# A change to a kernel

A Trainium2 kernel in raw Bass. Each change is traced through the code before it is run; then its result is given, and at the end why.

## The inputs

From the reference program:

~~~python
kernel_name = 'mk_adj_resnorm_d2_adj_r2_885b19'
~~~

The reference program's inputs, by name, type and shape:

~~~text
x: float32 [16, 512, 128]
adj: float32 [16, 512, 512]
L0_gnn_w_se: float32 [3, 128]
L0_gnn_b_se: float32 [3]
L0_gnn_conv1_w: float32 [128, 128, 1]
L0_gnn_bn1_g: float32 [128]
L0_gnn_bn1_b: float32 [128]
L0_gnn_bn1_m: float32 [128]
L0_gnn_bn1_v: float32 [128]
L0_gnn_conv2_w: float32 [128, 128, 17]
L0_gnn_bn2_g: float32 [128]
L0_gnn_bn2_b: float32 [128]
L0_gnn_bn2_m: float32 [128]
L0_gnn_bn2_v: float32 [128]
L0_gnn_w_msg: float32 [128, 128]
L0_gnn_b_msg: float32 [128]
L0_gnn_w_ih: float32 [384, 256]
L0_gnn_b_ih: float32 [384]
L0_gnn_w_hh: float32 [384, 128]
L0_gnn_b_hh: float32 [384]
L1_gnn_W1: float32 [5, 128, 256]
L1_gnn_b1: float32 [5, 256]
L1_gnn_W2: float32 [5, 256, 128]
L1_gnn_b2: float32 [5, 128]
L1_gnn_fusion_w: float32 [5]
~~~

## The kernel

This version passes the check below. Parts that the changes do not touch are left out, as marked.

~~~python
import itertools
import numpy as np
import concourse.bass as bass
from concourse import mybir
from contextlib import ExitStack
B, N, D = 16, 512, 128
TAPS = 17
PAD = (TAPS - 1) // 2
EPS = 1e-5
GROUPS = [list(range(25)), [0, 1, 2, 3, 4, 5, 6, 7, 8], [0, 9, 10, 11, 12, 13, 14],
          [6, 7, 8, 12, 13, 14], [3, 4, 5, 9, 10, 11]]
HID = 256
# ... lines 13 to 16 left out
PAIRS = B // 2
GSIZE = [2 * len(g) for g in GROUPS]
GOFF = [sum(GSIZE[:g]) for g in range(len(GROUPS))]
CC = sum(GSIZE)
NG = len(GROUPS)
CH = N // D
# ... lines 23 to 69 left out
    for side, rows in enumerate(dist_rows()):
# ... lines 71 to 76 left out
def gnn_kernel(nc, xT, adjT, consts, vecs, w_rows, b_rows, w_c1, w_c2, w_ih, w_hh, w_msg, b_msg,
# ... lines 78 to 84 left out
    with ctx:
        def sb(name, shape, dt=fp32):
            return ctx.enter_context(nc.sbuf_tensor(name, shape, dt))
        def sem(name):
            return ctx.enter_context(nc.semaphore(name))
# ... lines 90 to 107 left out
        gw2 = wraw[:].rearrange("p (g h o) -> p g h o", g=NG, h=2)
# ... lines 109 to 118 left out
        adj = sb("adj", [128, CH, N])
# ... lines 120 to 148 left out
        gw1 = flat2[:, 0:NG * HID].rearrange("p (g h) -> p g h", g=NG)
        x1 = sb("x1", [64, PAIRS, D])
        y_first = sb("y_first", [128, D]); base_first = sb("base_first", [128, 1]); rs_first = sb("rs_first", [128, 1])
        ac = sb("ac", [CC + NG, PAIRS, CC])
        dg = sb("dg", [CC, 4, PAIRS])
        dinv = sb("dinv", [CC, PAIRS])
        fw = sb("fw", [CC, NG]); fs = sb("fs", [CC, 4]); fe = sb("fe", [CC, NG]); wcol = sb("wcol", [CC, 1])
        gb1 = sb("gb1", [128, NG, 2])
        ring = [ctx.enter_context(nc.psum_tensor(f"ring{i}", [128, N], fp32)) for i in range(2)]
        p_outer = ctx.enter_context(nc.psum_tensor("p_outer", [128, N], fp32))
        p_middle = ctx.enter_context(nc.psum_tensor("p_middle", [128, N], fp32))
        p_r, p_z, p_gi, p_gh = [ctx.enter_context(nc.psum_tensor(n, [128, N], fp32)) for n in ("p_r", "p_z", "p_gi", "p_gh")]
        s_cst = sem("s_cst"); s_vec = sem("s_vec"); s_wc1d = sem("s_wc1d"); s_wrowd = sem("s_wrowd")
        s_brow = sem("s_brow"); s_wmsgd = sem("s_wmsgd"); s_bmsg = sem("s_bmsg"); s_w2d = [sem(f"s_w2d{i}") for i in range(3)]; s_wgd = sem("s_wgd")
        s_gd = sem("s_gd"); s_gw1d = sem("s_gw1d"); s_acd = sem("s_acd"); s_zero = sem("s_zero")
        s_prm = sem("s_prm"); s_shift = sem("s_shift"); s_f0 = sem("s_f0"); s_wsum = sem("s_wsum"); s_wtap = sem("s_wtap")
        s_w1s = sem("s_w1s"); s_whi = sem("s_whi"); s_wlo = sem("s_wlo"); s_w4l = sem("s_w4l"); s_wgs = sem("s_wgs")
        s_ac = sem("s_ac")
        s_deg = sem("s_deg"); s_dg = sem("s_dg"); s_dpow = sem("s_dpow"); s_dinv = sem("s_dinv")
        s_fw = sem("s_fw"); s_fe = sem("s_fe"); s_wcol = sem("s_wcol")
        s_x = [sem(f"s_x{p}") for p in range(4)]
        s_adj = [sem(f"s_adj{c}") for c in range(CH)]
        s_xh = sem("s_xh"); s_xl = sem("s_xl")
        s_rows = sem("s_rows"); s_rowb = sem("s_rowb"); s_ab = sem("s_ab"); s_val = sem("s_val"); s_valh = sem("s_valh")
        s_left = sem("s_left"); s_right = [sem(f"s_right{p}") for p in range(2)]
        s_c1 = sem("s_c1"); s_h1 = sem("s_h1"); s_steps = sem("s_steps"); s_f = sem("s_f")
        s_t12 = sem("s_t12"); s_t12h = sem("s_t12h"); s_t12l = sem("s_t12l"); s_t04 = sem("s_t04"); s_t04h = sem("s_t04h"); s_t04l = sem("s_t04l")
        s_t3h = sem("s_t3h"); s_t3l = sem("s_t3l")
        s_msg = sem("s_msg"); s_mt = sem("s_mt"); s_mh = sem("s_mh"); s_ml = sem("s_ml"); s_m0 = sem("s_m0")
        s_d = sem("s_d"); s_e = [sem(f"s_e{c}") for c in range(CH)]
        s_am = [sem(f"s_am{c}") for c in range(CH)]; s_amh = sem("s_amh"); s_aml = sem("s_aml")
        s_sum = [sem(f"s_stream{i}") for i in range(5)]; s_ev = sem("s_ev"); s_pq = sem("s_pq"); s_v = sem("s_v")
        s_cx = sem("s_cx"); s_w0 = sem("s_w0"); s_w2 = sem("s_w2"); s_ch = sem("s_ch"); s_cl = sem("s_cl")
        s_nmp = sem("s_nmp"); s_nh = sem("s_nh"); s_nl = sem("s_nl")
        s_gx = sem("s_gx"); s_gr = sem("s_gr"); s_gi = sem("s_gi"); s_gz = sem("s_gz")
        s_rt = sem("s_rt"); s_zt = sem("s_zt"); s_ghb = sem("s_ghb"); s_gg = sem("s_gg"); s_tt = sem("s_tt"); s_nn = sem("s_nn")
        s_ya = sem("s_ya"); s_yb = sem("s_yb"); s_y2 = sem("s_y2")
        s_t = sem("s_t"); s_yn = sem("s_yn"); s_st = sem("s_st"); s_mv = sem("s_mv"); s_scaled = sem("s_scaled"); s_base = sem("s_base"); s_rs = sem("s_rs"); s_nmr = sem("s_nmr"); s_nb = sem("s_nb"); s_grow = sem("s_grow"); s_yo = sem("s_yo")
        s_out = [sem(f"s_out{p}") for p in range(2)]
        s_spread = sem("s_spread"); s_columns = sem("s_columns"); s_combined = sem("s_combined"); s_msel = sem("s_msel")
        s_gathered = sem("s_gathered"); s_agT = sem("s_agT"); s_first = sem("s_first"); s_hid0 = sem("s_hid0"); s_hid1 = sem("s_hid1")
        s_second = sem("s_second"); s_sT = sem("s_sT"); s_back = sem("s_back"); s_ss = sem("s_ss"); s_agg2 = sem("s_agg2")
        s_o2 = sem("s_o2"); s_scattered = sem("s_scattered"); s_yfin = sem("s_yfin")
        s_fin = sem("s_fin")
        s_head_act = sem("s_head_act"); s_head_dve = sem("s_head_dve"); s_head_pool = sem("s_head_pool"); s_t0 = sem("s_t0")
# ... lines 194 to 197 left out
        LOTS = [(0, 4), (4, PAIRS - 1), (PAIRS - 1, PAIRS)]
        EARLY, LATE = (0, 1), (2,)
        def part(t, a, rows, width):
            flat = {2: lambda: t, 3: lambda: t.rearrange("p a b -> p (a b)"),
                    4: lambda: t.rearrange("p a b c -> p (a b c)")}[len(t.shape)]()
            return flat[0:rows, a:a + PAIRS * width].rearrange("p (j w) -> p j w", w=width)
        m0 = yn[:].rearrange("p c d -> p (c d)")
        diag = part(he[:], 0, CC, CC)
# ... lines 206 to 227 stand in the diff
            return LOTS[i][1] - LOTS[i][0]
        def pairs(h):
            return slice(HP * h, HP * h + HP)
        def group(g):
            return slice(GOFF[g], GOFF[g] + GSIZE[g])
# ... lines 233 to 240 stand in the diff
                pe.wait_ge(s_diag, 2)
                for h in range(2):
                    mm(BC_BANKS[h][0:CC, 0:HP * CC], cst[0:CC, C_SAME:C_SAME + CC], diag[:, pairs(h), :]).then_inc(s_spread, 1)
            def combine(self, pe, mm):
                for h in range(2):
                    pe.wait_ge(s_columns, h + 1)
                    mm(MSEL_BANKS[h][0:64, 0:HP * CC], cst[0:CC, C_SELT:C_SELT + 64], ac[0:CC, pairs(h), :]).then_inc(s_combined, 1)
            def aggregate(self, pe, mm, i):
# ... lines 249 to 288 stand in the diff
                    last = nc.tensor.transpose(TS_BANKS[i][0:CC, D * n:D * n + D], sT[:, j, :], cst[:, C_ID:C_ID + D])
# ... lines 290 to 296 stand in the diff
            def residual(self, pe, mm, i):
                mm(SC_BANKS[i][0:64, 0:D * lot_size(i)], cst[0:64, C_ID:C_ID + 64], x1[:, lot(i), :], True, False)
            def scatter(self, pe, mm, i):
                pe.wait_ge(s_o2, i + 1)
                first = i in EARLY
                mm(SC_BANKS[i][0:64, 0:D * lot_size(i)], cst[0:CC, C_SELT:C_SELT + 64], o2[:, lot(i), :], first, True).then_inc(s_scattered, 1)
        class GroupsAct:
            def degree_factors(self, act):
                act.wait_ge(s_dinv, 2); act.wait_ge(s_t3h, PAIRS); act.wait_ge(s_t3l, PAIRS)
                for j in range(PAIRS):
                    last = nc.scalar.activation(diag[:, j, :], cst[0:CC, C_ID:C_ID + CC], ACT.Identity, scale=dinv[:, j:j + 1])
                last.then_inc(s_diag, 1)
                for j in range(PAIRS):
                    last = nc.scalar.activation(ac[0:CC, j, :], ac[0:CC, j, :], ACT.Identity, scale=dinv[:, j:j + 1])
                last.then_inc(s_diag, 1)
            def combined(self, act):
                for h in range(2):
                    act.wait_ge(s_combined, h + 1)
                    nc.scalar.activation(msel[:, pairs(h), :], banked(MSEL_BANKS[h], 64, CC), ACT.Copy).then_inc(s_msel, 1)
            def channels(self, act, i):
# ... lines 317 to 340 stand in the diff
                nc.scalar.activation(o2[:, lot(i), :], banked(AGG2_BANKS[i], CC, D, lot_size(i)), ACT.Relu,
                                     scale=wcol[:, 0:1]).then_inc(s_o2, 1)
        def residual_sum(j):
            return SC_BANKS[2][0:64, 0:D] if j == PAIRS - 1 else yfin[:, j, :]
        def groups_power(pool, e):
            js = lot(e)
# ... lines 347 to 350 left out
        class GroupsDVE:
            def prepare(self, dve):
                TT, TS = nc.vector.tensor_tensor, nc.vector.tensor_scalar
                dve.wait_ge(s_fe, 1)
                nc.vector.tensor_tensor_reduce(out=fw[:], in0=fe[:], in1=cst[0:CC, C_G5:C_G5 + NG], scale=1.0, scalar=0.0,
                                               op0=ALU.mult, op1=ALU.add, accum_out=fs[:, 3:4]).then_inc(s_wcol, 1)
                nc.vector.reciprocal(fs[:, 0:1], fs[:, 2:3]).then_inc(s_wcol, 1)
                dve.wait_ge(s_wcol, 2)
                TT(wcol[:], fs[:, 3:4], fs[:, 0:1], ALU.mult).then_inc(s_wcol, 1)
            def columns(self, dve):
                for h in range(2):
# ... lines 362 to 377 stand in the diff
                    nc.vector.tensor_tensor(yfin[:, lot(i), :], banked(SC_BANKS[i], 64, D, lot_size(i)), x1[:, lot(i), :], ALU.add).then_inc(s_zz, 1)
                    dve.wait_ge(s_zz, i + 1)
                for j in range(*LOTS[i]):
                    last = nc.vector.bn_stats(gst[:, j, :], residual_sum(j))
                last.then_inc(s_gst, 1)
            def moments(self, dve, e):
                dve.wait_ge(s_gst, e + 1)
                for j in range(*LOTS[e]):
                    last = nc.vector.bn_aggr(gmv[:, j, :], gst[:, j, :])
                last.then_inc(s_gmv, 1)
            def normalise(self, dve, i):
                dve.wait_ge(s_gmv, i + 1); dve.wait_ge(s_grs, i + 1)
                for j in range(*LOTS[i]):
                    last = nc.vector.tensor_scalar(yfin[:, j, :], residual_sum(j), gmv[:, j, 0:1], grs[:, j:j + 1], ALU.subtract, ALU.mult)
                last.then_inc(s_yfin, 1)
        g_pe, g_act, g_dve = GroupsPE(), GroupsAct(), GroupsDVE()
# ... lines 394 to 433 left out
        def static(b, value):
            return isinstance(b, int) and b == value
# ... lines 436 to 441 left out
        def both(bank_, width):
            return bank_[:, 0:2 * NM].rearrange("p (b i) -> p b i", b=2)[:, :, 0:width]
        R_MSG, R_T, R_NMP = ring[1], ring[0], ring[1]
        D_ODD, D_EVEN = (p_outer, ring[0], ring[1], p_gh), (p_middle, p_outer, ring[0], ring[1])
        FIRST_MSG = p_z
        FIRST_D = (ring[0], ring[1], p_r, p_z)
        GATE = {"r": 0, "z": 1, "n": 2}
# ... lines 449 to 455 left out
        def _(sp):
            def load_adj(b, c):
                sp.dma_start(adj[:, c, :], adjT[b, D * c:D * c + D, :]).then_inc(s_adj[c], 16)
# ... lines 459 to 490 left out
            for c in range(CH):
                sp.wait_ge(s_am[c], 1)
                load_adj(1, c)
            sp.dma_start(fw[:], g_fw[:, :].to_broadcast([CC, NG])).then_inc(s_gd, 16)
            sp.dma_start(gb1[:], g_b1[:, :, :]).then_inc(s_gd, 16)
            sp.wait_ge(s_wgs, 2)
            sp.dma_start(gw2, g_w2.rearrange("g (h p) o -> p g h o", p=128)).then_inc(s_gd, 16)
            def step(b, v, n):
                if static(b, B - 1):
                    sp.wait_ge(s_cx, PAIRS)
                    sp.dma_start(gw1, g_w1.rearrange("g p h -> p g h")).then_inc(s_gw1d, 16)
# ... lines 502 to 517 left out
            for c in range(CH):
                sp.wait_ge(s_am[c], 2)
# ... lines 520 to 522 left out
            sp.dma_start(ac[CC:CC + NG, :, :], consts[0:NG, C_G5T:C_G5T + CC].unsqueeze(1).broadcast_to([NG, PAIRS, CC])).then_inc(s_bias, 16)
            sp.dma_start(ss[CC:CC + NG, :, :], g_b2.unsqueeze(1).broadcast_to([NG, PAIRS, D])).then_inc(s_bias, 16)
# ... lines 525 to 532 left out
        def _(pe):
            def mm(out_, w, x, start=True, stop=True):
                return nc.tensor.matmul(out_, w, x, start=start, stop=stop, skip_group_check=True)
# ... lines 536 to 539 left out
            def rows(v):
                for q in range(2):
                    last = mm(p_gh[64 * q:64 * q + 64, :], wrow[:], xin[:, (v + q) % 4, :])
                last.then_inc(s_rows, 1)
# ... lines 544 to 557 left out
            def stream(k, to, low, count, weights=0):
                w_h, w_l = (w0_h, w1_h, w2_h, w3_h, w4_h)[k], (w0_l, w1_l, w2_l, w3_l, w4_l)[k]
                at = (2, 0, 1, 4, 3)[k]
                groups = w_h.shape[1]
# ... lines 562 to 573 left out
            def stream_single(k, to):
                w, at = {0: (wc2[:, 0::3, :], 2), 4: (wc2[:, 2::3, :], 3)}[k]
                groups = w.shape[1]
# ... lines 577 to 579 left out
            def gate(out_, name, source, v_h, v_l, start, stop):
                cols = slice(D * GATE[name], D * GATE[name] + D)
                return mm3(out_[:], wg_h[:, source, cols], wg_l[:, source, cols], v_h, v_l, start, stop)
            def gate_high(out_, name, source, v_h, start):
                cols = slice(D * GATE[name], D * GATE[name] + D)
                mm(out_[:], wg_h[:, source, cols], v_h, start, False)
                mm(out_[:], wg_l[:, source, cols], v_h, False, False)
            def gate_low(out_, name, source, v_l, stop):
                cols = slice(D * GATE[name], D * GATE[name] + D)
# ... lines 589 to 598 left out
            def first():
                pe.wait_ge(s_wc1d, 16)
                for q in range(2):
                    pe.wait_ge(s_x[q], 16)
                    mm(ring[q][:], wc1[:], xin[:, q, :]).then_inc(s_c1, 1)
# ... lines 604 to 624 left out
                for c in range(CH):
                    pe.wait_ge(s_am[c], 1)
# ... lines 627 to 632 left out
                gate(p_gh, "n", 2, x_h[0][:], x_l[0][:], True, True).then_inc(s_gx, 1)
# ... lines 634 to 644 left out
                gate(p_r, "r", 0, c_h[:, 0, :], c_l[:, 0, :], False, True).then_inc(s_gr, 1)
                gate(p_gi, "n", 0, c_h[:, 0, :], c_l[:, 0, :], False, True).then_inc(s_gi, 1)
                gate(p_z, "z", 0, c_h[:, 0, :], c_l[:, 0, :], False, True).then_inc(s_gz, 1)
# ... lines 648 to 660 left out
            def even(b, v, n):
# ... lines 662 to 679 left out
                after(pe, s_ghb, n(0)); gate(p_gh, "n", 2, xb_h, xb_l, True, True).then_inc(s_gx, 1)
# ... lines 681 to 685 left out
                gate_low(p_r, "r", 1, n_l[:], False)
                gate(p_z, "z", 1, n_h[:], n_l[:], False, False)
                after(pe, s_tt, n(0)); gate(p_gi, "n", 1, n_h[:], n_l[:], True, False)
                after(pe, s_ch, n.pair(1)); after(pe, s_cl, n.pair(1))
                gate(p_r, "r", 0, cb_h, cb_l, False, True).then_inc(s_gr, 1)
                gate(p_gi, "n", 0, cb_h, cb_l, False, True).then_inc(s_gi, 1)
                gate(p_z, "z", 0, cb_h, cb_l, False, True).then_inc(s_gz, 1)
            def odd(b, v, n):
# ... lines 694 to 696 left out
                more = not static(b, B - 1)
                if static(b, B - 1):
                    pe.wait_ge(s_w0, PAIRS); pe.wait_ge(s_w2, PAIRS); pe.wait_ge(s_e[1], B)
                    g_pe.spread(pe, mm)
                if more:
                    for k in range(1, 3):
                        pe.wait_ge(s_x[(v + k) % 4], x_count(n, v, k))
                    after(pe, s_ghb, n(0))
                    rows(v + 1)
                    after(pe, s_xh, n(3)); after(pe, s_xl, n(3))
                    after(pe, s_w0, n.pair(0)); after(pe, s_pq, n.pair(0)); after(pe, s_e[0], n(1))
                    conv1(q, p_middle)
                    after(pe, s_w2, n.pair(0)); after(pe, s_e[1], n(1))
                    conv1(r, p_outer)
                    after(pe, s_e[3], n(1))
                    msg(q, R_MSG)
                after(pe, s_rt, n(0))
                gate(p_r, "r", 2, xb_h, xb_l, True, False)
                gate(p_r, "r", 0, cb_h, cb_l, False, False)
                after(pe, s_zt, n(0))
                gate(p_z, "z", 2, xb_h, xb_l, True, False)
                gate(p_z, "z", 0, cb_h, cb_l, False, False)
                after(pe, s_tt, n(0))
                gate(p_gi, "n", 0, cb_h, cb_l, True, False)
                if static(b, B - 1):
                    g_pe.combine(pe, mm)
                if more:
                    after(pe, s_val, n.pair(1))
                after(pe, s_ghb, n(0)); gate(p_gh, "n", 2, xb_h, xb_l, True, True).then_inc(s_gx, 1)
# ... lines 726 to 731 left out
                if static(b, B - 1):
                    pe.wait_ge(s_msel, 2)
                    pe.wait_ge(s_grow, B - 2)
                    for i in EARLY:
                        g_pe.aggregate(pe, mm, i)
                if more:
                    after(pe, s_t12h, n.pair(1))
                    after(pe, s_h1, n(3))
                    stream(1, p_outer, s_t12l, n.pair(1))
                    stream(2, p_middle, s_t12l, n.pair(1))
                after(pe, s_nh, n(1))
                gate_high(p_r, "r", 1, n_h[:], False)
                after(pe, s_nl, n(1))
                if more:
                    after(pe, s_left, n.pair(1)); after(pe, s_right[0], n.pair(1) * 96 - 80)
                    after(pe, s_ev, n.pair(1)); after(pe, s_yn, n(0)); after(pe, s_ghb, n(1))
                    dist(q, D_ODD)
                gate_low(p_r, "r", 1, n_l[:], True).then_inc(s_gr, 1)
                gate(p_gi, "n", 1, n_h[:], n_l[:], False, True).then_inc(s_gi, 1)
                gate(p_z, "z", 1, n_h[:], n_l[:], False, True).then_inc(s_gz, 1)
            def step(b, v, n):
                (odd if v % 2 else even)(b, v, n)
            first()
# ... lines 755 to 783 stand in the diff
            g_pe.scatter(pe, mm, 1)
            g_pe.scatter(pe, mm, 2)
        @block.scalar
        def _(act):
            A = nc.scalar.activation
            def x_high(v, n, k):
                after(act, s_x[(v + k) % 4], x_count(n, v, k)); after(act, s_gx, n(k - 3))
                A(x_h[(v + k) % 4][:], xin[:, (v + k) % 4, :], ACT.Copy).then_inc(s_xh, 1)
            def rows_factor(n, k):
                after(act, s_rows, n.pair(k + 1)); after(act, s_val, n.pair(k))
                A(ab, p_gh[:], ACT.Identity, bias=rowb[:, 0:1], scale=cst[:, C_ROW:C_ROW + 1]).then_inc(s_ab, 1)
            def rows_high(n, k):
                after(act, s_val, n.pair(k + 1)); after(act, s_left, n.pair(k))
                A(val_h[:], val, ACT.Copy).then_inc(s_valh, 1)
            def first_conv(n, k, slot, source):
                after(act, s_c1, n(k + 1)); after(act, s_f, n.pair(0))
                A(h1[:, slot, PAD:PAD + N], source[:], ACT.Relu, bias=prm[:, P_A1:P_A1 + 1],
                  scale=prm[:, P_S1:P_S1 + 1]).then_inc(s_h1, 1)
            def inner_high(n):
                after(act, s_t12, n.pair(1)); after(act, s_sum[1], n.pair(0)); after(act, s_sum[2], n.pair(0)); after(act, s_t12l, n.pair(0))
                A(t_h[:, 0:2], t_raw[:, 0:2], ACT.Copy).then_inc(s_t12h, 1)
            def outer_high(n):
                after(act, s_t04, n.pair(1)); after(act, s_sum[0], n.pair(0)); after(act, s_sum[4], n.pair(0)); after(act, s_t04l, n.pair(-1))
                A(t_h[:, 2:4], t_raw[:, 2:4], ACT.Copy).then_inc(s_t04h, 1)
            def middle_high(n):
                after(act, s_f, n.pair(1)); after(act, s_sum[3], n.pair(0)); after(act, s_t3l, n.pair(0))
                A(t_h[:, 4], phases(ef, 0)[:, 1], ACT.Copy).then_inc(s_t3h, 1)
            def first_sum(n, source, ev=ev):
                after(act, s_sum[1], n.pair(1)); after(act, s_pq, n.pair(0))
                A(ev, both(source, NM), ACT.Identity, bias=prm[:, P_A2:P_A2 + 1], scale=prm[:, P_NH:P_NH + 1]).then_inc(s_ev, 1)
            def msg_high(p, n, k):
                after(act, s_mt, n(k + 1)); after(act, s_nmp, n(k - 1))
                A(m_h[p][:], mt[:], ACT.Relu).then_inc(s_mh, 1)
# ... lines 817 to 819 left out
            def node_rows(n, k):
                after(act, s_t, n(k + 1)); after(act, s_yo, n(k)); after(act, s_grow, n(k))
                A(yn[:].rearrange("p c d -> p (c d)"), R_T[:], ACT.Copy).then_inc(s_yn, 1)
            def conv_out(n):
                after(act, s_cx, n.pair(1)); after(act, s_w0, n.pair(1)); after(act, s_w2, n.pair(1)); after(act, s_gz, n(0))
                A(c_h[:], cv[:, :, 0:N], ACT.Relu).then_inc(s_ch, 1)
            def neighbours(n):
                after(act, s_nmp, n(1)); after(act, s_gz, n(0))
                A(n_h[:], R_NMP[:], ACT.Copy).then_inc(s_nh, 1)
            def gate_n(n):
                after(act, s_gx, n(1)); after(act, s_tt, n(0))
                A(gg, p_gh[:], ACT.Identity, bias=prm[:, P_HB:P_HB + 1], scale=0.5).then_inc(s_ghb, 1)
            def gates(n):
                after(act, s_gr, n(1)); after(act, s_gg, n(0))
                A(rt, p_r[:], ACT.Tanh, bias=prm[:, P_RH:P_RH + 1], scale=0.5).then_inc(s_rt, 1)
                after(act, s_gz, n(1)); after(act, s_yb, n(0)); after(act, s_ya, n(0))
                A(zt, p_z[:], ACT.Tanh, bias=prm[:, P_ZH:P_ZH + 1], scale=0.5).then_inc(s_zt, 1)
            def candidate(n, k):
                after(act, s_tt, n(k + 1)); after(act, s_yb, n(k))
                A(nn, tt, ACT.Tanh, bias=vec[:, V_IN:V_IN + 1]).then_inc(s_nn, 1)
            def first():
# ... lines 841 to 855 left out
                A(ab, p_gh[:], ACT.Identity, bias=rowb[:, 0:1], scale=cst[:, C_ROW:C_ROW + 1]).then_inc(s_ab, 1)
                act.wait_ge(s_val, 1)
                A(val_h[:], val, ACT.Copy).then_inc(s_valh, 1)
                middle_high(o)
                act.wait_ge(s_mt, 1)
                A(m0, mt[:], ACT.Relu).then_inc(s_m0, 1)
                act.wait_ge(s_wsum, 2)
                A(w3_h[:], u3, ACT.Copy).then_inc(s_whi, 1)
# ... lines 864 to 867 left out
                A(w1_h[:], u1, ACT.Copy).then_inc(s_whi, 1)
                inner_high(o)
                act.wait_ge(s_wtap, 3)
                A(w2_h[:], u2, ACT.Copy).then_inc(s_whi, 1)
                act.wait_ge(s_wgd, 32)
                A(wg_h[:], wg, ACT.Copy).then_inc(s_wgs, 1)
                x_high(0, z, 2)
                x_high(0, z, 3)
                A(w0_h[:], wc2[:, 0::3, :], ACT.Copy).then_inc(s_whi, 1)
                act.wait_ge(s_mt, 2)
                A(m_h[1][:], mt[:], ACT.Relu).then_inc(s_mh, 1)
                act.wait_ge(s_prm, 6)
                first_sum(o, p_middle, ev0)
                A(w4_h[:], wc2[:, 2::3, :], ACT.Copy).then_inc(s_whi, 1)
# ... lines 882 to 888 left out
                A(fe[:], fw[:], ACT.Exp, bias=fs[:, 1:2], accum_out=fs[:, 2:3]).then_inc(s_fe, 1)
                gates(z)
            def normalise(q, n, k, pair=None, head=None):
                after(act, s_nb, n(k + 1)); after(act, s_rs, n(k + 1))
                act.wait_ge(s_out[q], dma_count(n, q, k))
                for c in range(CH):
                    rows_ = head if head is not None and c == 0 else yn[:, c, :]
                    last = A(yo[q][:, c, :], rows_, ACT.Identity, bias=nb[:, c:c + 1], scale=rs[:, c:c + 1])
                last.then_inc(s_yo, 1)
                if pair is not None:
                    node_share(q, n, k, pair)
            def node_share(q, n, k, pair):
                after(act, s_nb, n(k + 1)); after(act, s_rs, n(k + 1))
                A(x1[SLOT * q:SLOT * q + GN, pair, :], yn[0:GN, 0, :], ACT.Identity, bias=nb[0:GN, CH:CH + 1],
                  scale=rs[0:GN, CH:CH + 1]).then_inc(s_grow, 1)
# ... lines 904 to 908 left out
            def mask_high(n):
# ... lines 910 to 912 left out
                A(am_h[:], am[:], ACT.Copy).then_inc(s_amh, 1)
            def even(b, v, n):
# ... lines 915 to 921 left out
                if static(b, B - 2):
                    g_act.degree_factors(act)
# ... lines 924 to 929 left out
            def odd(b, v, n):
                more = not static(b, B - 1)
# ... lines 932 to 935 left out
                if more:
                    first_conv(n, 1, 0, p_middle)
                    first_conv(n, 2, 1, p_outer)
                    rows_high(n, 0)
                if not static(b, 1):
                    normalise(1, n, -2, pair_of(b, v, -2))
# ... lines 942 to 945 left out
                else:
                    g_act.combined(act)
# ... lines 948 to 951 left out
                if more:
                    gate_n(n)
                    middle_high(n)
                    first_sum(n, p_outer)
# ... lines 956 to 958 left out
                else:
                    act.wait_ge(s_ya, B - 1)
                    for i in EARLY:
                        g_act.channels(act, i)
                    node_share(0, n, -1, PAIRS - 1)
# ... lines 964 to 967 left out
            first()
# ... lines 969 to 978 left out
            A(rt[:, HEAD], p_r[:, HEAD], ACT.Tanh, bias=prm[:, P_RH:P_RH + 1], scale=0.5).then_inc(s_head_act, 1)
            A(rt[:, REST], p_r[:, REST], ACT.Tanh, bias=prm[:, P_RH:P_RH + 1], scale=0.5).then_inc(s_rt, 1)
            act.wait_ge(s_head_dve, V_TT); act.wait_ge(s_yb, B - 1)
            A(nn[:, HEAD], tt[:, HEAD], ACT.Tanh, bias=vec[:, V_IN:V_IN + 1]).then_inc(s_head_act, 1)
            act.wait_ge(s_gz, B); act.wait_ge(s_ya, B - 1)
            A(zt[:, HEAD], p_z[:, HEAD], ACT.Tanh, bias=prm[:, P_ZH:P_ZH + 1], scale=0.5).then_inc(s_head_act, 1)
            A(zt[:, REST], p_z[:, REST], ACT.Tanh, bias=prm[:, P_ZH:P_ZH + 1], scale=0.5).then_inc(s_zt, 1)
            g_act.hidden(act, 0)
            act.wait_ge(s_t0, 1)
            A(y_first[:], R_T[:, HEAD], ACT.Copy).then_inc(s_head_act, 1)
# ... lines 989 to 1014 stand in the diff
            TT, TS = nc.gpsimd.tensor_tensor, nc.gpsimd.tensor_scalar
            nc.gpsimd.memset(minus[:], -1.0)
            for tile, first, last in ((vscale, 1.0 + EPS, 1.0), (vshift, 4 * EPS * EPS, 4 * EPS)):
                nc.gpsimd.memset(tile[:, 0:CH], first)
                nc.gpsimd.memset(tile[:, CH:CH + 1], last)
            nc.gpsimd.memset(half[:], -0.5).then_inc(s_zero, 1)
# ... lines 1021 to 1023 left out
            nc.gpsimd.memset(ac[0:CC, :, :], 0.0).then_inc(s_zero, 1)
# ... lines 1025 to 1048 left out
            def powers(n, k):
# ... lines 1050 to 1056 left out
                after(pool, s_grow, n(k))
                TT(rs[:], base[:], cst[:, C_MH:C_MH + CH + 1], ALU.pow).then_inc(s_rs, 1)
                after(pool, s_mv, n(k + 1)); after(pool, s_rs, n(k + 1)); after(pool, s_nb, n(k))
                TT(nmr[:, 0:CH], mv[:, :, 0], rs[:, 0:CH], ALU.mult)
                TT(nmr[:, CH:CH + 1], mv[:, 0, 0:1], rs[:, CH:CH + 1], ALU.mult).then_inc(s_nmr, 1)
                after(pool, s_nmr, n(k + 1))
                TT(nb[:], nmr[:], minus[:], ALU.mult).then_inc(s_nb, 1)
            def step(b, v, n):
                if static(b, B - 2):
# ... lines 1066 to 1075 stand in the diff
                    TT(dg[:, 3, :], dg[:, 2, :], cst[0:CC, C_MH:C_MH + PAIRS], ALU.pow).then_inc(s_dpow, 1)
            batches(pool, step)
            pool.wait_ge(s_head_dve, V_MV)
            TS(base_first[:], mv[:, 0, 1:2], 1.0, 4 * EPS, ALU.mult, ALU.add).then_inc(s_head_pool, 1)
            pool.wait_ge(s_head_pool, G_BASE)
            TT(rs_first[:], base_first[:], cst[:, C_MH:C_MH + 1], ALU.pow).then_inc(s_head_pool, 1)
# ... lines 1082 to 1085 left out
        def _(dve):
# ... lines 1087 to 1090 left out
            def rows_val(n, k):
                after(dve, s_ab, n.pair(k + 1)); after(dve, s_valh, n.pair(k))
                STT(val, p_gh[:], brow[:, 0:1], ab, ALU.add, ALU.mult).then_inc(s_val, 1)
# ... lines 1094 to 1126 left out
            def mask(n, k, c):
# ... lines 1128 to 1130 left out
                TT(am[:, c, :], am[:, c, :], adj[:, c, :], ALU.mult).then_inc(s_am[c], 1)
            def gate_mid(n, k):
                after(dve, s_rt, n(k + 1)); after(dve, s_ghb, n(k + 1))
                STT(gg, rt, 1.0, gg, ALU.add, ALU.mult).then_inc(s_gg, 1)
                after(dve, s_gg, n(k + 1)); after(dve, s_gi, n(k + 1)); after(dve, s_nn, n(k))
                TT(tt, p_gi[:], gg, ALU.add).then_inc(s_tt, 1)
            def keep_share(v, n, k, spare=None, split=None):
                after(dve, s_zt, n(k + 1)); after(dve, s_y2, n(k))
# ... lines 1139 to 1152 left out
            def moments(n, k):
                for c in range(CH):
                    last = nc.vector.bn_aggr(mv[:, c, :], st[:, c, :])
                last.then_inc(s_mv, 1)
# ... lines 1157 to 1160 left out
            def second_sums(n):
# ... lines 1162 to 1164 left out
                STT(vv[:, 2], both(p_outer, NM), prm[:, P_N23:P_N23 + 1], pq[:, 0], ALU.mult, ALU.add).then_inc(s_v, 1)
# ... lines 1166 to 1170 left out
            def add_first(n):
                after(dve, s_sum[0], n.pair(1)); after(dve, s_cx, n.pair(1))
                STT(tiles(cv, 0), both(p_middle, TILE3), prm[:, P_H2:P_H2 + 1], tiles(cv, 0), ALU.mult, ALU.add).then_inc(s_w0, 1)
            def add_last(n):
                after(dve, s_sum[4], n.pair(1)); after(dve, s_cx, n.pair(1))
                STT(tiles(cv, 2), both(p_outer, TILE3), prm[:, P_S2:P_S2 + 1], tiles(cv, 2), ALU.mult, ALU.add).then_inc(s_w2, 1)
# ... lines 1177 to 1185 left out
            def first():
# ... lines 1187 to 1218 left out
                STT(tiles(cv, 0), both(p_outer, TILE3), prm[:, P_H2:P_H2 + 1], tiles(xpad[:, 0:2], 0), ALU.mult, ALU.add).then_inc(s_w0, 1)
# ... lines 1220 to 1227 left out
                STT(tiles(cv, 2), both(p_middle, TILE3), prm[:, P_S2:P_S2 + 1], tiles(xpad[:, 0:2], 2), ALU.mult, ALU.add).then_inc(s_w2, 1)
# ... lines 1229 to 1233 left out
                STT(tiles(cv, 2), both(p_outer, TILE3), prm[:, P_N23:P_N23 + 1], tiles(cv, 2), ALU.mult, ALU.add).then_inc(s_v, 1)
# ... lines 1235 to 1248 left out
                TT(ac[0:CC, :, :], ac[0:CC, :, :], cst[0:CC, C_ID:C_ID + CC].unsqueeze(1).broadcast_to([CC, PAIRS, CC]), ALU.add).then_inc(s_ac, 1)
                dve.wait_ge(s_sum[2], 1); dve.wait_ge(s_ev, 1)
                STT(pq0[:, 0], both(p_outer, NM), prm[:, P_N6:P_N6 + 1], ev0, ALU.mult, ALU.add)
                STT(pq0[:, 1], both(p_outer, NM), prm[:, P_P6:P_P6 + 1], ev0, ALU.mult, ALU.add).then_inc(s_pq, 1)
# ... lines 1253 to 1260 left out
                CP(dg[:, 0, :], p_gi[0:CC, 0:PAIRS]).then_inc(s_dg, 1)
# ... lines 1262 to 1277 left out
            def even(b, v, n):
# ... lines 1279 to 1292 left out
                moments(n, -1)
# ... lines 1294 to 1296 left out
            def odd(b, v, n):
                more = not static(b, B - 1)
# ... lines 1299 to 1303 left out
                if not more:
                    g_dve.columns(dve)
# ... lines 1306 to 1314 left out
                else:
                    g_dve.prepare(dve)
# ... lines 1317 to 1320 left out
                if not more:
                    moments(n, -1)
                neighbours_low(n)
                if more:
                    moments(n, -1)
                    middle_low(n)
                    outer_low(n)
                if more:
                    first_sums(n, p_middle)
# ... lines 1330 to 1333 left out
            first()
            batches(dve, step)
            dve.wait_ge(s_head_act, A_RT); dve.wait_ge(s_ghb, B)
            STT(gg[:, HEAD], rt[:, HEAD], 1.0, gg[:, HEAD], ALU.add, ALU.mult).then_inc(s_head_dve, 1)
            dve.wait_ge(s_head_dve, V_GG); dve.wait_ge(s_gi, B); dve.wait_ge(s_nn, B - 1)
            TT(tt[:, HEAD], p_gi[:, HEAD], gg[:, HEAD], ALU.add).then_inc(s_head_dve, 1)
            dve.wait_ge(s_rt, B)
            STT(gg[:, REST], rt[:, REST], 1.0, gg[:, REST], ALU.add, ALU.mult).then_inc(s_gg, 1)
            dve.wait_ge(s_gg, B)
            TT(tt[:, REST], p_gi[:, REST], gg[:, REST], ALU.add).then_inc(s_tt, 1)
# ... lines 1344 to 1348 left out
            TT(y2[:, HEAD], ya[:, HEAD], yb[:, HEAD], ALU.subtract).then_inc(s_head_dve, 1)
            g_dve.hidden(dve, 0)
            dve.wait_ge(s_head_act, A_YN); dve.wait_ge(s_mv, B - 1)
            nc.vector.bn_stats(st[:, 0, :], y_first[:]).then_inc(s_head_dve, 1)
            dve.wait_ge(s_head_dve, V_ST); dve.wait_ge(s_base, B - 1); dve.wait_ge(s_nmr, B - 1); dve.wait_ge(s_grow, B - 1)
            nc.vector.bn_aggr(mv[:, 0, :], st[:, 0, :]).then_inc(s_head_dve, 1)
# ... lines 1355 to 1361 stand in the diff
            dve.wait_ge(s_nn, B)
# ... lines 1363 to 1370 stand in the diff
            last.then_inc(s_st, 1)
            dve.wait_ge(s_st, B)
# ... lines 1373 to 1388 stand in the diff
    import concourse.bacc as bacc
    from concourse.bass_utils import run_bass_kernel_spmd
    a = lambda t: np.asarray(t)
    c = np.ascontiguousarray
    b_ih, b_hh = a(L0_gnn_b_ih).reshape(3, D), a(L0_gnn_b_hh).reshape(3, D)
    vecs = c(np.stack([a(L0_gnn_bn1_g), a(L0_gnn_bn1_b), a(L0_gnn_bn1_m), a(L0_gnn_bn1_v),
# ... lines 1395 to 1398 left out
    for side, rows in enumerate(dist_rows()):
        for r, (k, _, _, _) in enumerate(rows):
# ... lines 1401 to 1405 left out
    arrays = {
        "xT": c(a(x).transpose(0, 2, 1)), "adjT": c(a(adj).transpose(0, 2, 1)), "consts": constants(),
# ... lines 1408 to 1411 left out
        "g_w1": a(L1_gnn_W1), "g_b1": c(a(L1_gnn_b1).reshape(NG, 2, D).transpose(2, 0, 1)),
        "g_w2": a(L1_gnn_W2), "g_b2": a(L1_gnn_b2), "g_fw": a(L1_gnn_fusion_w).reshape(1, NG),
# ... lines 1414 to 1420 left out
~~~

## The check

Each version is built for the chip and then run in the instruction-level simulator with its race detector on. The run must end, and the outputs must be finite and agree with the reference within bounds. A version can fail by a data race, a semaphore race, a deadlock, NaN or inf, wrong values, a read of memory that it has not written, or a refusal by the build. The simulator fills memory that was never written with NaN and refuses most reads of bytes that still belong to an earlier tile.

## Change 1, to the kernel above

~~~diff
--- before.py
+++ after.py
@@ -206,22 +206,22 @@
         msel = part(he[:], PAIRS * CC, 64, CC)
         agT, hT0, hT1 = part(xpad[:], 0, 128, CC), part(flat2, NG * HID, 128, CC), part(he[:], 0, 128, CC)
         hT = (hT0, hT1)
-        hz = adj[:].rearrange("p a b -> p (a b)")[:, 0:2 * NG * CC].rearrange("p (k g c) -> p k g c", k=2, g=NG)
         sT = part(adj[:], 2 * NG * CC, 128, CC)
         ss, o2 = part(am[:], 0, CC + NG, D), part(am[:], PAIRS * D, CC, D)
         yfin = rows2[0:64, 0:PAIRS * D].rearrange("p (j d) -> p j d", d=D)
         gst = sb("gst", [64, PAIRS, 6]); gmv = sb("gmv", [64, PAIRS, 2]); gbase = sb("gbase", [64, PAIRS]); grs = sb("grs", [64, PAIRS])
-        s_bias = sem("s_bias"); s_zz = sem("s_zz"); s_diag = sem("s_diag"); s_hz = sem("s_hz")
+        s_bias = sem("s_bias"); s_zz = sem("s_zz"); s_diag = sem("s_diag"); s_ss1 = sem("s_ss1")
         s_gmv = sem("s_gmv"); s_gbase = sem("s_gbase"); s_grs = sem("s_grs"); s_gst = sem("s_gst")
         BC_BANKS = MSEL_BANKS = (p_outer, p_middle)
-        TR_BANKS = (p_outer, p_middle, ring[1])
-        W1_BANKS = (p_outer, p_middle, ring[1], p_gh, p_r, p_z)
-        W2_BANKS = (p_gi, p_r, p_z)
-        W1_LATE = (ring[0], p_middle)
-        W2_LATE = p_gi
-        TS_BANKS = (p_outer, p_middle)
-        AGG2_BANKS = (ring[1], p_gh, p_r)
+        TR_BANKS = (p_outer, p_middle, p_z)
+        W1_BANKS = ((p_outer, p_middle), (ring[1], p_gh), (ring[1], p_gh), (p_z, p_gi), (p_r, p_middle))
+        W2_BANKS = (p_gi, p_r, ring[1], p_z, p_r)
+        LATE_BANKS = (p_outer, p_middle)
+        TS_BANKS = (p_middle, p_gh, p_gi)
+        AGG2_BANKS = (ring[1], p_z, p_r)
         SC_BANKS = (p_outer, p_middle, ring[0])
+        AHEAD, JOINT = (0, 1), (2, 3, 4)
+        TURN = {0: 1, 1: 2, "late": 3, 2: 4, 3: 5, 4: 6}
         def lot(i):
             return slice(*LOTS[i])
         def lot_size(i):
@@ -233,8 +233,12 @@
         def banked(bank_, rows, width, count=HP):
             return bank_[0:rows, 0:count * width].rearrange("p (j w) -> p j w", w=width)
         def cols(bank_, g):
-            return bank_[:, 0:(PAIRS - 1) * GSIZE[g]].rearrange("p (j w) -> p j w", w=GSIZE[g])
-        ERL = slice(0, PAIRS - 1)
+            count = PAIRS - 1 if g in AHEAD else PAIRS
+            return bank_[:, 0:count * GSIZE[g]].rearrange("p (j w) -> p j w", w=GSIZE[g])
+        def of(g):
+            return slice(0, PAIRS - 1) if g in AHEAD else slice(0, PAIRS)
+        def late(k, g):
+            return LATE_BANKS[k][:, group(g)]
         HEAD, REST = slice(0, D), slice(D, N)
         class GroupsPE:
             def spread(self, pe, mm):
@@ -249,40 +253,37 @@
                 for n, j in enumerate(range(*LOTS[i])):
                     last = mm(TR_BANKS[i][:, CC * n:CC * n + CC], x1[:, j, :], msel[:, j, :])
                 last.then_inc(s_gathered, 1)
-            def first_early(self, pe, mm, groups):
-                for g in groups:
+            def first(self, pe, mm, g):
+                if g == 1:
+                    pe.wait_ge(s_ghb, B)
+                if g == 2:
+                    pe.wait_ge(s_hid0, 2); pe.wait_ge(s_hid1, 2)
+                if g >= 3:
+                    pe.wait_ge(s_sT, g - 2)
+                if g == 4:
+                    pe.wait_ge(s_hid1, TURN["late"])
+                for k in range(2):
+                    mm(cols(W1_BANKS[g][k], g), gw1[:, g, D * k:D * k + D], agT[:, of(g), group(g)]).then_inc(s_first, 1)
+            def first_late(self, pe, mm):
+                pe.wait_ge(s_agT, 3); pe.wait_ge(s_hid0, 1); pe.wait_ge(s_hid1, 1)
+                for k in range(2):
+                    for g in AHEAD:
+                        last = mm(late(k, g), gw1[:, g, D * k:D * k + D], agT[:, PAIRS - 1, group(g)])
+                last.then_inc(s_first, 1)
+            def second(self, pe, mm, g):
+                pe.wait_ge(s_hid0, TURN[g]); pe.wait_ge(s_hid1, TURN[g])
+                if g == 0:
+                    pe.wait_ge(s_tt, B)
+                if g == 1:
+                    pe.wait_ge(s_rt, B)
+                for k in range(2):
+                    last = mm(cols(W2_BANKS[g], g), gw2[:, g, k, :], hT[k][:, of(g), group(g)], k == 0, k == 1)
+                last.then_inc(s_second, 1)
+            def second_late(self, pe, mm):
+                pe.wait_ge(s_hid0, TURN["late"]); pe.wait_ge(s_hid1, TURN["late"])
+                for g in AHEAD:
                     for k in range(2):
-                        if g == 2:
-                            pe.wait_ge((s_rt, s_zt)[k], B)
-                        if g >= 3:
-                            pe.wait_ge((s_hid0, s_hid1)[k], g - 2)
-                        if (g, k) == (1, 1):
-                            pe.wait_ge(s_ghb, B)
-                        if (g, k) == (4, 0):
-                            pe.wait_ge(s_agT, 3)
-                        mm(cols(W1_BANKS[(2 * g + k) % 6], g), gw1[:, g, D * k:D * k + D],
-                           agT[:, ERL, group(g)]).then_inc(s_first, 1)
-            def second_early(self, pe, mm, groups):
-                for g in groups:
-                    pe.wait_ge(s_hid0, g + 1); pe.wait_ge(s_hid1, g + 1)
-                    if g in (1, 2):
-                        pe.wait_ge((s_hid0, s_hid1)[g - 1], 3)
-                    if g >= 3:
-                        pe.wait_ge(s_sT, g - 2)
-                    for k in range(2):
-                        last = mm(cols(W2_BANKS[g % 3], g), gw2[:, g, k, :], hT[k][:, ERL, group(g)], k == 0, k == 1)
-                    last.then_inc(s_second, 1)
-            def first_late(self, pe, mm):
-                pe.wait_ge(s_agT, 3)
-                for k in range(2):
-                    for g in range(NG):
-                        last = mm(W1_LATE[k][:, group(g)], gw1[:, g, D * k:D * k + D], agT[:, PAIRS - 1, group(g)])
-                    last.then_inc(s_first, 1)
-            def second_late(self, pe, mm):
-                for k in range(2):
-                    pe.wait_ge((s_hid0, s_hid1)[k], NG + 1)
-                    for g in range(NG):
-                        last = mm(W2_LATE[0:CC, 0:D], hz[:, k, g, :], gw2[:, g, k, :], g == 0 and k == 0, g == NG - 1 and k == 1)
+                        last = mm(late(0, g), gw2[:, g, k, :], hT[k][:, PAIRS - 1, group(g)], k == 0, k == 1)
                 last.then_inc(s_second, 1)
             def back(self, pe, mm, i):
                 for n, j in enumerate(range(*LOTS[i])):
@@ -290,7 +291,10 @@
                 last.then_inc(s_back, 1)
             def aggregate2(self, pe, mm, i):
                 pe.wait_ge(s_bias, 32)
-                pe.wait_ge(s_ss, i + 1)
+                if i == 1:
+                    pe.wait_ge(s_ss1, 1)
+                else:
+                    pe.wait_ge(s_ss, 1 + i // 2)
                 for n, j in enumerate(range(*LOTS[i])):
                     last = mm(AGG2_BANKS[i][0:CC, D * n:D * n + D], ac[:, j, :], ss[:, j, :])
                 last.then_inc(s_agg2, 1)
@@ -317,24 +321,24 @@
                 act.wait_ge(s_gathered, i + 1); act.wait_ge(s_x[0], 16 * (B // 4 + 1))
                 nc.scalar.activation(agT[:, lot(i), :], banked(TR_BANKS[i], 128, CC, lot_size(i)), ACT.Copy).then_inc(s_agT, 1)
             def hidden(self, act, g):
-                act.wait_ge(s_first, 2 * g + 1)
-                nc.scalar.activation(hT0[:, ERL, group(g)], cols(W1_BANKS[(2 * g) % 6], g), ACT.Relu,
+                act.wait_ge(s_first, 2 * g + 1 + (g in JOINT))
+                nc.scalar.activation(hT0[:, of(g), group(g)], cols(W1_BANKS[g][0], g), ACT.Relu,
                                      bias=gb1[:, g, 0:1]).then_inc(s_hid0, 1)
             def hidden_late(self, act):
-                act.wait_ge(s_hz, 1)
-                act.wait_ge(s_first, 2 * NG + 1)
-                for g in range(NG):
-                    last = nc.scalar.activation(hz[:, 0, g, group(g)], W1_LATE[0][:, group(g)], ACT.Relu, bias=gb1[:, g, 0:1])
+                act.wait_ge(s_first, 5)
+                for g in AHEAD:
+                    last = nc.scalar.activation(hT0[:, PAIRS - 1, group(g)], late(0, g), ACT.Relu, bias=gb1[:, g, 0:1])
                 last.then_inc(s_hid0, 1)
             def support(self, act, g):
-                act.wait_ge(s_second, g + 1)
-                nc.scalar.activation(sT[:, ERL, group(g)], cols(W2_BANKS[g % 3], g), ACT.Copy).then_inc(s_sT, 1)
-            def rows_early(self, act, i):
+                act.wait_ge(s_second, TURN[g])
+                nc.scalar.activation(sT[:, of(g), group(g)], cols(W2_BANKS[g], g), ACT.Copy).then_inc(s_sT, 1)
+            def support_late(self, act):
+                act.wait_ge(s_second, TURN["late"])
+                ahead = slice(0, GOFF[len(AHEAD)])
+                nc.scalar.activation(sT[:, PAIRS - 1, ahead], LATE_BANKS[0][:, ahead], ACT.Copy).then_inc(s_sT, 1)
+            def rows(self, act, i):
                 act.wait_ge(s_back, i + 1)
                 nc.scalar.activation(ss[0:CC, lot(i), :], banked(TS_BANKS[i], CC, D, lot_size(i)), ACT.Copy).then_inc(s_ss, 1)
-            def rows_late(self, act):
-                act.wait_ge(s_second, NG + 1)
-                nc.scalar.activation(ss[0:CC, PAIRS - 1, :], W2_LATE[0:CC, 0:D], ACT.Copy).then_inc(s_ss, 1)
             def weigh(self, act, i):
                 act.wait_ge(s_wcol, 3)
                 act.wait_ge(s_agg2, i + 1)
@@ -362,16 +366,17 @@
                     dve.wait_ge(s_spread, h + 1)
                     nc.vector.tensor_tensor(ac[0:CC, pairs(h), :], ac[0:CC, pairs(h), :], banked(BC_BANKS[h], CC, CC), ALU.mult).then_inc(s_columns, 1)
             def hidden(self, dve, g):
-                dve.wait_ge(s_first, 2 * g + 2)
-                nc.vector.tensor_scalar(hT1[:, ERL, group(g)], cols(W1_BANKS[(2 * g + 1) % 6], g), gb1[:, g, 1:2], 0.0,
+                dve.wait_ge(s_first, 2 * g + 2 + (g in JOINT))
+                nc.vector.tensor_scalar(hT1[:, of(g), group(g)], cols(W1_BANKS[g][1], g), gb1[:, g, 1:2], 0.0,
                                         ALU.add, ALU.max).then_inc(s_hid1, 1)
             def hidden_late(self, dve):
-                dve.wait_ge(s_hz, 1)
-                dve.wait_ge(s_first, 2 * NG + 2)
-                for g in range(NG):
-                    last = nc.vector.tensor_scalar(hz[:, 1, g, group(g)], W1_LATE[1][:, group(g)], gb1[:, g, 1:2], 0.0,
-                                                   ALU.add, ALU.max)
+                dve.wait_ge(s_first, 5)
+                for g in AHEAD:
+                    last = nc.vector.tensor_scalar(hT1[:, PAIRS - 1, group(g)], late(1, g), gb1[:, g, 1:2], 0.0, ALU.add, ALU.max)
                 last.then_inc(s_hid1, 1)
+            def rows(self, dve, i):
+                dve.wait_ge(s_back, i + 1)
+                nc.vector.tensor_copy(ss[0:CC, lot(i), :], banked(TS_BANKS[i], CC, D, lot_size(i))).then_inc(s_ss1, 1)
             def sums(self, dve, i):
                 dve.wait_ge(s_scattered, i + 1)
                 if i in EARLY:
@@ -755,29 +760,31 @@
             batches(pe, step)
             pe.wait_ge(s_nl, B)
             pe.wait_ge(s_agT, 2); pe.wait_ge(s_gw1d, 16)
-            g_pe.first_early(pe, mm, range(1))
+            g_pe.first(pe, mm, 0)
             pe.wait_ge(s_head_dve, V_Y2); pe.wait_ge(s_yn, B - 1)
             nc.tensor.transpose(R_T[:, HEAD], y2[:, HEAD], cst[:, C_ID:C_ID + D]).then_inc(s_t0, 1)
-            g_pe.first_early(pe, mm, range(1, 3))
-            pe.wait_ge(s_tt, B)
-            g_pe.second_early(pe, mm, range(1))
-            pe.wait_ge(s_grow, B); pe.wait_ge(s_hid0, 2)
+            g_pe.first(pe, mm, 1)
+            g_pe.second(pe, mm, 0)
+            g_pe.second(pe, mm, 1)
+            pe.wait_ge(s_grow, B); pe.wait_ge(s_zt, B)
             g_pe.aggregate(pe, mm, 2)
-            g_pe.first_early(pe, mm, range(3, NG))
             pe.wait_ge(s_y2, B); pe.wait_ge(s_head_act, A_YN)
             for c in range(1, CH):
                 last = nc.tensor.transpose(R_T[:, D * c:D * c + D], y2[:, D * c:D * c + D], cst[:, C_ID:C_ID + D])
             last.then_inc(s_t, 1)
-            g_pe.second_early(pe, mm, range(1, 3))
-            pe.wait_ge(s_yn, B); pe.wait_ge(s_hid1, 4)
             g_pe.first_late(pe, mm)
-            g_pe.second_early(pe, mm, range(3, NG))
-            pe.wait_ge(s_sT, NG); pe.wait_ge(s_hid1, NG + 1)
-            for i in EARLY:
+            g_pe.first(pe, mm, 2)
+            g_pe.first(pe, mm, 3)
+            g_pe.first(pe, mm, 4)
+            g_pe.second_late(pe, mm)
+            for g in JOINT:
+                g_pe.second(pe, mm, g)
+            pe.wait_ge(s_yn, B)
+            g_pe.residual(pe, mm, 2)
+            pe.wait_ge(s_sT, NG + 1)
+            for i in range(3):
                 g_pe.back(pe, mm, i)
             g_pe.aggregate2(pe, mm, 0)
-            g_pe.second_late(pe, mm)
-            g_pe.residual(pe, mm, 2)
             g_pe.aggregate2(pe, mm, 1)
             g_pe.scatter(pe, mm, 0)
             g_pe.aggregate2(pe, mm, 2)
@@ -989,26 +996,24 @@
             act.wait_ge(s_tt, B)
             A(nn[:, REST], tt[:, REST], ACT.Tanh, bias=vec[:, V_IN:V_IN + 1]).then_inc(s_nn, 1)
             g_act.hidden(act, 1)
+            normalise(0, last, -2)
+            g_act.support(act, 0)
+            g_act.support(act, 1)
+            g_act.channels(act, 2)
+            g_act.hidden_late(act)
             g_act.hidden(act, 2)
-            g_act.channels(act, 2)
-            g_act.support(act, 0)
             g_act.hidden(act, 3)
             g_act.hidden(act, 4)
-            normalise(0, last, -2)
+            g_act.support_late(act)
             act.wait_ge(s_t, B); act.wait_ge(s_yo, B - 1); act.wait_ge(s_grow, B - 1)
             A(yn[:, 1:CH, :].rearrange("p c d -> p (c d)"), R_T[:, REST], ACT.Copy).then_inc(s_yn, 1)
-            g_act.support(act, 1)
-            g_act.support(act, 2)
-            g_act.hidden_late(act)
-            g_act.support(act, 3)
-            g_act.support(act, 4)
-            for i in EARLY:
-                g_act.rows_early(act, i)
-            g_act.weigh(act, 0)
+            for g in JOINT:
+                g_act.support(act, g)
+            g_act.rows(act, 0)
+            g_act.rows(act, 2)
+            for i in range(3):
+                g_act.weigh(act, i)
             normalise(1, last, -1, None, y_first[:])
-            g_act.rows_late(act)
-            g_act.weigh(act, 1)
-            g_act.weigh(act, 2)
             store_groups(act, 2, 1)
         @block.gpsimd
         def _(pool):
@@ -1066,10 +1071,6 @@
                     TS(dg[:, 0, :], dg[:, 1, :], -1.0, 1.0, ALU.mult, ALU.add).then_inc(s_dinv, 1)
                     pool.wait_ge(s_dinv, 1); pool.wait_ge(s_dpow, 1)
                     TT(dinv[:], dg[:, 3, :], dg[:, 0, :], ALU.mult).then_inc(s_dinv, 1)
-                if static(b, B - 1):
-                    for c in range(CH):
-                        pool.wait_ge(s_am[c], B)
-                    nc.gpsimd.memset(hz[:], 0.0).then_inc(s_hz, 1)
                 powers(n, -1)
                 if static(b, 1):
                     pool.wait_ge(s_dg, 3)
@@ -1355,7 +1356,6 @@
             dve.wait_ge(s_zt, B)
             STT(ya[:, REST], zt[:, REST], 3.0, xin[:, (B - 1) % 4, REST], ALU.add, ALU.mult).then_inc(s_ya, 1)
             g_dve.hidden(dve, 1)
-            g_dve.hidden(dve, 2)
             dve.wait_ge(s_head_dve, V_MV); dve.wait_ge(s_head_pool, G_RS)
             TS(x1[SLOT:SLOT + GN, PAIRS - 1, :], y_first[0:GN, :], mv[0:GN, 0, 0:1], rs_first[0:GN, :],
                ALU.subtract, ALU.mult).then_inc(s_grow, 1)
@@ -1363,8 +1363,9 @@
             STT(yb[:, REST], zt[:, REST], -1.0, nn[:, REST], ALU.add, ALU.mult).then_inc(s_yb, 1)
             dve.wait_ge(s_ya, B); dve.wait_ge(s_yb, B)
             TT(y2[:, REST], ya[:, REST], yb[:, REST], ALU.subtract).then_inc(s_y2, 1)
-            g_dve.hidden(dve, 3)
-            g_dve.hidden(dve, 4)
+            g_dve.hidden_late(dve)
+            for g in JOINT:
+                g_dve.hidden(dve, g)
             dve.wait_ge(s_yn, B)
             for c in range(1, CH):
                 last = nc.vector.bn_stats(st[:, c, :], yn[:, c, :])
@@ -1373,16 +1374,12 @@
             for c in range(1, CH):
                 last = nc.vector.bn_aggr(mv[:, c, :], st[:, c, :])
             last.then_inc(s_mv, 1)
-            g_dve.hidden_late(dve)
-            g_dve.sums(dve, 0)
-            g_dve.moments(dve, 0)
-            g_dve.sums(dve, 1)
-            g_dve.moments(dve, 1)
-            g_dve.normalise(dve, 0)
-            g_dve.sums(dve, 2)
-            g_dve.moments(dve, 2)
-            g_dve.normalise(dve, 1)
-            g_dve.normalise(dve, 2)
+            g_dve.rows(dve, 1)
+            for i in range(3):
+                g_dve.sums(dve, i)
+                g_dve.moments(dve, i)
+            for i in range(3):
+                g_dve.normalise(dve, i)
 def kernel(x, adj, L0_gnn_w_se, L0_gnn_b_se, L0_gnn_conv1_w, L0_gnn_bn1_g, L0_gnn_bn1_b, L0_gnn_bn1_m, L0_gnn_bn1_v,
            L0_gnn_conv2_w, L0_gnn_bn2_g, L0_gnn_bn2_b, L0_gnn_bn2_m, L0_gnn_bn2_v, L0_gnn_w_msg, L0_gnn_b_msg,
            L0_gnn_w_ih, L0_gnn_b_ih, L0_gnn_w_hh, L0_gnn_b_hh, L1_gnn_W1, L1_gnn_b1, L1_gnn_W2, L1_gnn_b2, L1_gnn_fusion_w):
~~~

### Trace

1. Hunks in order.
- Banks: `hz`, `s_hz` go, `s_ss1` comes. `TR_BANKS[2]` = `p_z`, per-group `W1_BANKS`/`W2_BANKS`, `LATE_BANKS`, new `TS_BANKS`, `AGG2_BANKS[1]` = `p_z`, `TURN`.
- `cols`, `of`, `late`: groups 0 and 1 take 7 pairs plus a late pass, groups 2 to 4 take 8 pairs.
- PE `first`, `first_late`, `second`, `second_late`: `s_first`, `s_second`, waits on `s_hid0`, `s_hid1`, `s_sT`.
- `aggregate2`: `s_ss`/`s_ss1`.
- ACT `hidden`, `hidden_late`, `support`, `support_late`, `rows`.
- DVE `hidden`, `hidden_late`, `rows`.
- PE tail and ACT tail reordered.
- Pool memset of `hz` removed, with its `s_am[c] >= B` waits.
- DVE tail reordered.

2. Shapes. `GSIZE` = 50, 18, 14, 12, 12, `GOFF` = 0, 50, 68, 82, 94, `CC` = 106. `cols` widths are 350, 126, 112, 96, 96 fp32, all within 512. `late(k, g)` covers columns 0:50 and 50:68. `TS_BANKS` lots are 512, 384 and 128 columns. `sT[:, 7, 0:68]` comes from `support_late`, `sT[:, 7, 68:106]` from groups 2 to 4, so `back(2)` reads written bytes. Every PSUM reader is ACT or DVE with one PSUM input.

3. Counts. `s_first`: `first(0)` 1, 2; `first(1)` 3, 4; `first_late` 5; `first(2)` 6, 7; `first(3)` 8, 9; `first(4)` 10, 11. ACT waits `2 * g + 1 + (g in JOINT)` = 1, 3, 6, 8, 10. DVE waits 2, 4, 7, 9, 11. Both late steps wait 5. `s_hid0` and `s_hid1` follow 0, 1, late, 2, 3, 4 = 1 to 6, equal to `TURN`. `s_second` and `s_sT` follow the same order, and `pe.wait_ge(s_sT, NG + 1)` = 6 is the final count. `s_ss`: `rows(0)` 1, `rows(2)` 2, and `1 + i // 2` gives 1 and 2. Each of these semaphores has a single incrementing engine.

4. Can the queues cycle? `second(1)` needs `s_hid0 >= 2`: ACT waits `s_tt >= B`, which DVE gives before `hidden(0)`. `s_grow >= B` comes from DVE's `TS(x1...)`, needing Pool's `G_RS` and `V_MV`, all ahead of `aggregate(2)`. PE waits `s_y2 >= B`: DVE needs `s_nn >= B`, given by ACT before `hidden(1)`. `first_late` needs `s_agT >= 3` from `channels(2)`, which follows `support(0)`, `support(1)` and `normalise(0, last, -2)`. That one needs `s_nb` from Pool's loop. ACT `support_late` needs `s_second >= 3`, which needs `s_hid0`/`s_hid1 >= 3`. PE `s_yn >= B` comes after `second(4)`, and ACT's `yn` copy needs `s_t` and `support_late` only. DVE `rows(1)` stands behind the `bn_stats` on `s_yn`, already met. No cycle forms in the printed lines.

5. Bank reuse, first layer. The Trainium skill (PSUM — Partial Sum Buffer) states that matmuls complete in program order and that ACT and DVE queues are FIFO.
- `first(1)` into `ring[1]`, `p_gh`: `pe.wait_ge(s_nl, B)` and `s_ghb >= B`. The body of `neighbours_low` is left out.
- `second(0)` into `p_gi`: `s_tt >= B`. The HEAD read precedes it on DVE.
- `second(1)` into `p_r`: `s_rt >= B`.
- `aggregate(2)` into `p_z`: `s_zt >= B`.
- `first_late` into `p_outer`, `p_middle`: `s_hid0 >= 1`, `s_hid1 >= 1`.
- `first(2)`: both hidden counts at 2.
- `first(3)` into `p_z`, `p_gi`: `s_agT >= 3` earlier on PE, and `s_sT >= 1`.
- `first(4)` into `p_r`, `p_middle`: `s_sT >= 2` and `s_hid1 >= 3`.

6. Second layer. Does `second_late` overwrite `p_outer` under ACT's `hidden_late`? `s_hid0 >= TURN["late"]` closes it. Its two groups share a bank, and group 1's start clears group 0's bits, but the loop is `for g: for k`, so group 0 is finished first and only bits are cleared, data stays. `second(2)` into `ring[1]` has `s_hid0 >= 4`. `second(3)` into `p_z` has `s_hid0 >= 5`, `second(4)` into `p_r` has `s_hid0 >= 6`. `residual(2)` into `ring[0]` has `s_yn >= B`. No other start lands in `ring[0]` before `scatter(2)` accumulates.

7. Later banks. `back` writes `p_middle` (`s_hid1 >= 6`), `p_gh` (`s_hid1 >= 4`), `p_gi` (`s_hid1 >= 5`). `aggregate2` writes `ring[1]`, `p_z`, `p_r`, last read by `support(2..4)`, covered by `s_sT >= 6`. `scatter(0)` writes `p_outer`, read by `support_late`, covered likewise. `scatter(1)` writes `p_middle`, read by `rows(0)`, covered by `s_ss >= 1`. ACT and DVE read different banks in each overlapping step: `p_outer`/`p_middle` late, `p_gh` for DVE `rows(1)`.

8. SBUF aliases. `hT1` overlays `diag` in `he`, elements 0:848, and `msel` sits at 848:1696, disjoint from it. `hT1[:, 7]` was unwritten before and lies inside the same range, read last by `spread` on PE ahead of the matmuls DVE waits for. `sT` in `adj`: do the lost `s_am[c] >= B` waits expose it? `support(0)` follows `s_second >= 1`, hence `s_hid1 >= 1`, a DVE instruction issued after every `mask`. DVE `rows(1)` writes `ss` in `am` after `s_back >= 2`, far behind PE's last `am` use. It writes partitions 0:106, the bias DMA writes 106:111.

9. `normalise(0, last, -2)` moves up, still before the `yn[:, 1:CH]` copy, which waits `s_yo >= B - 1`. That count is this instruction's increment. `normalise(1, last, -1, ...)` moves after the `weigh` calls and needs `s_nb >= B`, which follows DVE's `s_mv`, given before `rows(1)`. The Pool tail with `groups_power` is left out. DVE `sums(i)`, `moments(i)` wait `s_gst >= i + 1`, and `normalise(i)` waits `s_gmv`, `s_grs`. `normalise(2)` needs `s_grs >= 3` after `moments(2)`, which precedes it. `sums(0)` needs `scatter(0)`, thus `weigh(0)` and `aggregate2(0)`, none behind `normalise(1)`.

10. Values. The last pair now gets `W2` per group on its own columns, is transposed by `back(2)` and aggregated with the bias rows like the others. That equals the removed zero-padded sum over `hz`. `back(2)` writes `p_gi[0:106, 0:128]` and `rows(2)` copies exactly that. `yfin` in `rows2` and the base of `gw2` are partly left out, and their first writes keep their waits.

11. Weighing. Counts agree, every bank reuse has a closing wait, and no cycle appears. The riskiest new access is `first(4)` writing `p_middle` while DVE's `hidden_late` may read it, closed by `pe.wait_ge(s_hid1, TURN["late"])`. Next is the `sT` write into `adj`, ordered through `s_hid1` and DVE order. The forecast is a pass, with a race in the omitted lines as the remaining risk.

Verdict before the run: it passes the check (chance of passing: 82 in 100).

### Result

The version passed the check.

## Why change 1 passed

A near version failed with a data race:

~~~text
PsumBankConflict: PSUM bank conflict (core 0): Activation READ(p_outer) and the earlier DVE READ(p_outer) both use PSUM bank 2, partitions 0-31, and nothing orders them: the earlier instruction is DVE instruction #529 and engine Activation is only synchronized with DVE instructions through #527.
[cut]
~~~

From that version to this one:

~~~diff
--- before.py
+++ after.py
@@ -217,5 +217,5 @@
         W1_BANKS = ((p_outer, p_middle), (ring[1], p_gh), (ring[1], p_gh), (p_z, p_gi), (p_r, p_middle))
         W2_BANKS = (p_gi, p_r, ring[1], p_z, p_r)
-        LATE_BANK = p_outer
+        LATE_BANKS = (p_outer, p_middle)
         TS_BANKS = (p_middle, p_gh, p_gi)
         AGG2_BANKS = (ring[1], p_z, p_r)
@@ -239,5 +239,5 @@
             return slice(0, PAIRS - 1) if g in AHEAD else slice(0, PAIRS)
         def late(k, g):
-            return LATE_BANK[:, D * k + GOFF[g]:D * k + GOFF[g] + GSIZE[g]]
+            return LATE_BANKS[k][:, group(g)]
         HEAD, REST = slice(0, D), slice(D, N)
         class GroupsPE:
@@ -261,8 +261,10 @@
                 if g >= 3:
                     pe.wait_ge(s_sT, g - 2)
+                if g == 4:
+                    pe.wait_ge(s_hid1, TURN["late"])
                 for k in range(2):
                     mm(cols(W1_BANKS[g][k], g), gw1[:, g, D * k:D * k + D], agT[:, of(g), group(g)]).then_inc(s_first, 1)
             def first_late(self, pe, mm):
-                pe.wait_ge(s_agT, 3); pe.wait_ge(s_hid0, 1)
+                pe.wait_ge(s_agT, 3); pe.wait_ge(s_hid0, 1); pe.wait_ge(s_hid1, 1)
                 for k in range(2):
                     for g in AHEAD:
@@ -334,5 +336,5 @@
                 act.wait_ge(s_second, TURN["late"])
                 ahead = slice(0, GOFF[len(AHEAD)])
-                nc.scalar.activation(sT[:, PAIRS - 1, ahead], LATE_BANK[:, ahead], ACT.Copy).then_inc(s_sT, 1)
+                nc.scalar.activation(sT[:, PAIRS - 1, ahead], LATE_BANKS[0][:, ahead], ACT.Copy).then_inc(s_sT, 1)
             def rows(self, act, i):
                 act.wait_ge(s_back, i + 1)
~~~

The easiest place to break was the late pass for pair `PAIRS - 1`, where ACT and DVE evacuate the two halves of the hidden layer. Both `hidden_late` methods wait only `s_first >= 5`, and neither waits on the other engine. The line `return LATE_BANKS[k][:, group(g)]` sends half 0 to `p_outer` for ACT and half 1 to `p_middle` for DVE.

The near version put both halves in `LATE_BANK = p_outer`, at columns `D * k + GOFF[g]`: 0:68 for ACT and 128:196 for DVE. The message names an Activation read and an earlier DVE read of `p_outer` in bank 2, partitions 0-31, likely the two `hidden_late` steps. Disjoint columns do not help. The Trainium skill (PSUM — Partial Sum Buffer) states that two engines on one bank and quadrant collide, reads against reads included, and the message applies the same rule.

With `p_middle` come two added waits. `pe.wait_ge(s_hid1, 1)` in `first_late` covers DVE's `hidden(0)` read of the bank, though PE has by then already waited `s_hid1 >= 2` in `second(1)`, so it adds no order. `pe.wait_ge(s_hid1, TURN["late"])` holds `first(4)` until DVE's late read ends. A version with `p_middle` and without them was not run. The simulator pass settles nothing about the chip.

The trace in hindsight. No step's conclusion is false, but two statements are. Step 4 says that ACT's `yn` copy needs "`s_t` and `support_late` only", while the code also waits `s_yo >= B - 1` and `s_grow >= B - 1`. Step 9 has `sums(i)` wait `s_gst`, but `sums` waits `s_scattered` and raises `s_gst`, and only `moments` waits it. Step 7 decided it: "`p_outer`/`p_middle` late" names the split of banks that the near version lacked. Step 5 named both added waits, `s_hid1 >= 1` before `first_late` and `s_hid1 >= 3` before `first(4)`, of which only the second is not already implied by an earlier PE wait. Step 11 ranked the `first(4)` write as riskiest, while the demonstrated fault was the read against read that step 7 gave one clause. Left-out lines carried parts of step 4 (Pool's `s_nb`), step 5 (`neighbours_low`), step 8 (PE's last `am` use), step 9 (`groups_power`) and step 10 (`rows2`, `gw2`). The run settles those doubts for the simulator only.

To carry over. When a change packs matmul outputs that ACT and DVE evacuate on the same semaphore count, check that the two readers use different PSUM banks, since separate columns of one bank and quadrant still collide. For each bank newly taken, find the wait on its previous reader and the wait that its next writer makes.
